# A change to a kernel

A Trainium2 kernel in raw Bass for eight cores. Each change is traced through the code before it is run; then its result is given, and at the end why.

## The inputs

From the reference program:

~~~python
kernel_name = 'mk_seq_preln_d1_jaxref_2048_846929'
def setup_inputs(seed: int = 0):
    np.random.seed(seed)
    _w = jnp.asarray
    def _L0_attn_setup():
        import jax, jax.numpy as jnp
        import numpy as np
        B, T, D, S = (4, 4096, 2048, 2048)
        EPS = 1e-05
        def _rmsnorm(x, w, eps):
            var = jnp.mean(jnp.square(x), axis=-1, keepdims=True)
            return x * jax.lax.rsqrt(var + eps) * w
        def _linear_scan(f, z):
            def step(h, fz):
                f_t, z_t = fz
                h = f_t * h + z_t
                return (h, h)
            h0 = jnp.zeros((f.shape[0], f.shape[2]), dtype=f.dtype)
            fT = jnp.swapaxes(f, 0, 1)
            zT = jnp.swapaxes(z, 0, 1)
            _, hs = jax.lax.scan(step, h0, (fT, zT))
            return jnp.swapaxes(hs, 0, 1)
        key = jax.random.key(seed)
        ks = jax.random.split(key, 10)
        sd = 1.0 / np.sqrt(D)
        ss = 1.0 / np.sqrt(S)
        return {'x': jax.random.normal(ks[0], (B, T, D), dtype=jnp.float32), 'rms_w': jnp.ones((D,), dtype=jnp.float32), 'Wf_w': jax.random.uniform(ks[1], (S, D), minval=-sd, maxval=sd, dtype=jnp.float32), 'Wf_b': jax.random.uniform(ks[2], (S,), minval=-sd, maxval=sd, dtype=jnp.float32), 'Wzg_w': jax.random.uniform(ks[3], (S, D), minval=-sd, maxval=sd, dtype=jnp.float32), 'Wz_w': jax.random.uniform(ks[4], (S, D), minval=-sd, maxval=sd, dtype=jnp.float32), 'Wga_w': jax.random.uniform(ks[5], (S, D), minval=-sd, maxval=sd, dtype=jnp.float32), 'Wgb_w': jax.random.uniform(ks[6], (S, D), minval=-sd, maxval=sd, dtype=jnp.float32), 'Wout_w': jax.random.uniform(ks[7], (D, S), minval=-ss, maxval=ss, dtype=jnp.float32), 'Wout_b': jax.random.uniform(ks[8], (D,), minval=-ss, maxval=ss, dtype=jnp.float32)}
    _L0_attn_in = _L0_attn_setup()
    def _L0_ffn_setup():
        import jax, jax.numpy as jnp
        import numpy as np
        TOPK = 2
        key = jax.random.key(seed)
        ks = jax.random.split(key, 6)
        B, T, H, S, r, ad = (2, 4096, 2048, 32, 16, 32)
        h = jax.random.normal(ks[0], (B, T, H), dtype=jnp.float32)
        Wr = jax.random.normal(ks[1], (S, H), dtype=jnp.float32) * 0.02
        U = jax.random.normal(ks[2], (S, H, r), dtype=jnp.float32) * 0.02
        V = jax.random.normal(ks[3], (S, r, H), dtype=jnp.float32) * 0.02
        attr = jax.random.normal(ks[4], (S, ad), dtype=jnp.float32) * 0.02
        Wa = jax.random.normal(ks[5], (1, ad), dtype=jnp.float32) * 0.02
        return {'h': h, 'Wr': Wr, 'U': U, 'V': V, 'attr': attr, 'Wa': Wa}
    _L0_ffn_in = _L0_ffn_setup()
    _d = {
        "L0_attn_x": _L0_attn_in["x"],
        "L0_attn_rms_w": _L0_attn_in["rms_w"],
        "L0_attn_Wf_w": _L0_attn_in["Wf_w"],
        "L0_attn_Wf_b": _L0_attn_in["Wf_b"],
        "L0_attn_Wzg_w": _L0_attn_in["Wzg_w"],
        "L0_attn_Wz_w": _L0_attn_in["Wz_w"],
        "L0_attn_Wga_w": _L0_attn_in["Wga_w"],
        "L0_attn_Wgb_w": _L0_attn_in["Wgb_w"],
        "L0_attn_Wout_w": _L0_attn_in["Wout_w"],
        "L0_attn_Wout_b": _L0_attn_in["Wout_b"],
        "L0_ffn_Wr": _L0_ffn_in["Wr"],
        "L0_ffn_U": _L0_ffn_in["U"],
        "L0_ffn_V": _L0_ffn_in["V"],
        "L0_ffn_attr": _L0_ffn_in["attr"],
        "L0_ffn_Wa": _L0_ffn_in["Wa"],
    }
    _x0 = _d["L0_attn_x"]
    _d["L0_attn_x"] = jax.random.normal(jax.random.fold_in(jax.random.key(seed), 1), (8, 2048, 2048), dtype=_x0.dtype)
    del _x0
    return _d
~~~

## The kernel

This version passes the check below. Parts that the changes do not touch are left out, as marked.

~~~python
import numpy as np
from contextlib import ExitStack
import concourse.bass as bass
import concourse.mybir as mybir
from concourse.bass_utils import run_bass_kernel_spmd
F32 = mybir.dt.float32
BF16 = mybir.dt.bfloat16
AF = mybir.ActivationFunctionType
ALU = mybir.AluOpType
AX = mybir.AxisListType
EPS = 1e-5
D = T = S = 2048
NE, R, AD = 32, 16, 32
KD = 16
NC = 16
NJ = 8
H = 512
GA, GB, ZG, Z, F = range(5)
A11, S3, A12, A22, S1, S2, S4 = range(7)
B11, T4, B21, B22, T1, T2, T3 = range(7)
BANK_A, BANK_D, BANK_B, BANK_C = range(4)
PRODUCTS = (("P1", A11, B11, BANK_A), ("P6", S2, T2, BANK_D), ("P7", S3, T3, BANK_B),
            ("P5", S1, T1, BANK_C), ("P2", A12, B21, BANK_A), ("P4", A22, T4, BANK_B),
            ("P3", S4, B22, BANK_C))
BANK_OF = {"11": BANK_A, "22": BANK_D, "21": BANK_B, "12": BANK_C}
STEPS = [(p, b, sc) for p, b in ((GA, 0), (GB, 0), (GA, 1), (GB, 1), (ZG, 0), (ZG, 1), (Z, 0), (Z, 1), (F, 0), (F, 1))
         for sc in range(2)]
NS = len(STEPS)
GROUPS = [(0, p, 1) for p in range(5)]
GROUPS += [(j, p, i) for j in range(1, NJ)
           for p, i in ((GA, 0), (GA, 1), (GB, 0), (GB, 1), (ZG, 0), (ZG, 1), (Z, 0), (F, 0), (Z, 1), (F, 1))]
NG = len(GROUPS)
WHEN = {key: g for g, key in enumerate(GROUPS)}
SET_OF = [5 + g if j == 0 else 5 * j + 5 + p for g, (j, p, i) in enumerate(GROUPS)]
NSET = SET_OF[-1] + 1
FIRST = {m: SET_OF.index(m) for m in range(5, NSET)}
LAST = {m: NG - 1 - SET_OF[::-1].index(m) for m in range(5, NSET)}
SUMS_IN = {FIRST[m] - (1 if m <= 10 or m % 5 == F else 2): m for m in range(6, NSET)}
def v_bank(c, n):
    return n if c >= NC - 3 else (4, 5, 6, 4)[n]
def step_bank(h):
    return 2 * ((h // 2) % 2) + h % 2
def base_of(g):
    return 4 * ((g + 1) % 2)
def quarter(step):
    return str(step[1] + 1) + str(step[2] + 1)
def tr_bank(c):
    return 4 + 2 * (c % 2)
def dve_blocks(c):
    return 8 * (c % 2)
class Signal:
    def __init__(self, sem, known, step=1):
        self.sem, self.known, self.step = sem, known, step
        self.n = 0
        self.table = {}
    def mark(self, *key):
        self.n += self.step
        self.table[key] = self.n
        return self.step
    def at(self, *key):
        return self.known[key] if self.known else self.step
def build_program():
    return emit_program(emit_program({})[1])[0]
def emit_program(tables):
    nc = bass.Bass("TRN2", target_bir_lowering=False)
    x_h = nc.dram_tensor("x", [T, D], F32, kind="ExternalInput")
    wp_h = nc.dram_tensor("wp", [5 * NJ * 128, 4096], F32, kind="ExternalInput")
    wo_h = nc.dram_tensor("wo", [4 * 128, KD * 512], F32, kind="ExternalInput")
    u_h = nc.dram_tensor("u", [128, KD * 512], F32, kind="ExternalInput")
    v_h = nc.dram_tensor("v", [128, 4 * D], F32, kind="ExternalInput")
    wr_h = nc.dram_tensor("wr", [128, KD * NE], F32, kind="ExternalInput")
    rmsfb_h = nc.dram_tensor("rmsfb", [128, 2 * KD], F32, kind="ExternalInput")
    woutb_h = nc.dram_tensor("woutb", [1, D], F32, kind="ExternalInput")
    attwa_h = nc.dram_tensor("attwa", [AD, NE + 128], F32, kind="ExternalInput")
    id_h = nc.dram_tensor("idm", [128, 128], F32, kind="ExternalInput")
    out_h = nc.dram_tensor("out", [T, D], F32, kind="ExternalOutput")
    wob_h = nc.dram_tensor("wob", [4 * 128, KD * 512], BF16, kind="Internal")
    ub_h = nc.dram_tensor("ub", [128, KD * 512], BF16, kind="Internal")
    vb_h = nc.dram_tensor("vb", [128, 4 * D], BF16, kind="Internal")
    gs_h = nc.dram_tensor("gs", [8 * 128, 14 * 256], BF16, kind="Internal")
    es = ExitStack()
    E = es.enter_context
    aop = E(nc.sbuf_tensor("aop", [128, 2 * 7 * 8 * H], BF16))
    wset = E(nc.sbuf_tensor("wset", [128, 3 * 7 * 1024], BF16))
    cu = E(nc.sbuf_tensor("cu", [128, 6 * H], F32))
    sg = E(nc.sbuf_tensor("sg", [128, 2 * 2 * 1024], BF16))
    og = E(nc.sbuf_tensor("og", [128, 2 * 2 * 1024], BF16))
    zb = E(nc.sbuf_tensor("zb", [128, 2 * 2 * 1024], BF16))
    fh = E(nc.sbuf_tensor("fh", [128, 4 * 1024], BF16))
    idbf = E(nc.sbuf_tensor("idbf", [128, 128], BF16))
    rmsfb = E(nc.sbuf_tensor("rmsfb_s", [128, 2 * KD], F32))
    wr_sb = E(nc.sbuf_tensor("wr_sb", [128, KD * NE], BF16))
    attwa = E(nc.sbuf_tensor("attwa_s", [AD, NE + 128], F32))
    bout3 = E(nc.sbuf_tensor("bout3", [128, 512], F32))
    awb = E(nc.sbuf_tensor("awb", [128, NE], F32))
    s0 = E(nc.sbuf_tensor("s0", [128, 2], BF16))
    stats = E(nc.sbuf_tensor("stats", [128, 2 * 24], F32))
    lnp = E(nc.sbuf_tensor("lnp", [128, NC * 12], F32))
    l2 = E(nc.sbuf_tensor("l2", [128, 2 * 8], F32))
    rt = E(nc.sbuf_tensor("rt", [128, 2 * 16], F32))
    top8 = E(nc.sbuf_tensor("top8", [128, 2 * 8], F32))
    zap = E(nc.sbuf_tensor("zap", [128, 2 * NE], F32))
    msk = E(nc.sbuf_tensor("msk", [128, 2 * NE], F32))
    pexp = E(nc.sbuf_tensor("pexp", [128, 2 * NE], F32))
    g0 = E(nc.sbuf_tensor("g0", [128, 2 * NE], F32))
    junk = E(nc.sbuf_tensor("junk", [128, 2 * NE], F32))
    ps = [E(nc.psum_tensor(f"ps{i}", [128, 512], F32)) for i in range(8)]
    rmsw, wfb = rmsfb[:, 0:KD], rmsfb[:, KD:2 * KD]
    def a_op(i, op):
        return aop[:, (i * 7 + op) * 8 * H:(i * 7 + op + 1) * 8 * H]
    def w_op(m, op):
        return wset[:, ((m % 3) * 7 + op) * 1024:((m % 3) * 7 + op + 1) * 1024]
    def c_u(g, k):
        return cu[:, ((g % 2) * 3 + k) * H:((g % 2) * 3 + k + 1) * H]
    def block_of(buf, i, q):
        off = (i * 2 + int(q[1]) - 1) * 1024 + (int(q[0]) - 1) * H
        return buf[:, off:off + H]
    def state_of(buf, i, b):
        return buf[:, (i * 2 + b) * 1024:(i * 2 + b + 1) * 1024]
    def fb_of(q):
        off = (int(q[1]) - 1) * 1024 + (int(q[0]) - 1) * H
        return fh[:, off:off + H]
# ... lines 123 to 127 left out
    u_sb = aop1[:, 8192:16384]
    v_sb = aop1[:, 16384:24576]
    h2t = [aop0[:, 24576:26624], aop0[:, 26624:28672]]
    x1 = [aop1[:, 24576:28672].bitcast(F32), cu[:, 0:2048], wset[:, 17408:21504].bitcast(F32),
          zb[:].bitcast(F32)]
    bout = [wset[:, 3584 + n * 1024:4608 + n * 1024].bitcast(F32) for n in range(3)] + [bout3[:]]
    gin = [wset[:, 0:3584], wset[:, 13312:16896]]
    h2 = [sg[:, 0:2048], wset[:, 11264:13312]]
    gu = [sg[:, 2048:2560], sg[:, 2560:3072]]
    xin2 = [wset[:, 7168:11264].bitcast(F32), fh[:].bitcast(F32)]
    gut = [cu[:, 2048:2304].bitcast(BF16), cu[:, 2304:2560].bitcast(BF16)]
    psb = [p[:].bitcast(BF16) for p in ps]
    sc_ps = ps[7][:, 0:NE]
    gut_ps = psb[7][:, 512:1024]
    signals = {}
    def signal(name, step=1):
        signals[name] = Signal(E(nc.semaphore(name)), tables.get(name, {}), step)
        return signals[name]
    rms_ld = signal("rms_ld", 16)
    att_ld = signal("att_ld", 16)
    idbf_ld = signal("idbf_ld", 16)
    wr_ld = signal("wr_ld", 16)
    x_ld = [signal(f"x_ld{b}", 16) for b in range(6)]
    w_ld = [signal(f"w_ld{s}", 16) for s in range(3)]
    cast_st = signal("cast_st", 16)
    g_st = [signal(f"g_st{b}", 16) for b in range(4)]
    wo_ld = [signal(f"wo_ld{n}", 16) for n in range(4)]
    uv_ld = [signal(f"uv_ld{n}", 16) for n in range(2)]
    b_ld = signal("b_ld", 16)
    g_ld = [signal(f"g_ld{b}", 16) for b in range(2)]
    x2_ld = [signal(f"x2_ld{b}", 16) for b in range(2)]
    h2t_ld = [signal(f"h2t_ld{b}", 16) for b in range(2)]
    out_st = [signal(f"out_st{b}", 16) for b in range(4)]
    pe_aw = signal("pe_aw")
    pe_tr = signal("pe_tr")
    pe_prod = signal("pe_prod")
    pe_wout = signal("pe_wout")
    pe_h2t = signal("pe_h2t")
    pe_route = signal("pe_route")
    pe_v = signal("pe_v")
    pool_xn = signal("pool_xn")
    act_aw = signal("act_aw")
    act_ln = signal("act_ln")
    act_ev = signal("act_ev")
    act_c1 = signal("act_c1")
    act_gate = signal("act_gate")
    act_bias = signal("act_bias")
    act_ln2 = signal("act_ln2")
    act_route = signal("act_route")
    dve_init = signal("dve_init")
    dve_ln = signal("dve_ln")
    dve_ev = signal("dve_ev")
    dve_ssum = signal("dve_ssum")
    dve_tsum = signal("dve_tsum")
    dve_u = signal("dve_u")
    dve_gate = signal("dve_gate")
    dve_x1 = signal("dve_x1")
    dve_ln2 = signal("dve_ln2")
    dve_route = signal("dve_route")
    dve_out = signal("dve_out")
    def pool_program(e):
        def load_w(m):
            if m in (3, 4, 5, 6, 7):
                e.wait_ge(pe_prod.sem, pe_prod.at("step", m - 3, 1, 1))
            elif m >= 8:
                e.wait_ge(pe_prod.sem, pe_prod.at(LAST[m - 3], "P3"))
            n = m if m < 5 else m - 5
            e.dma_start(out=wset[:, (m % 3) * 7168:(m % 3) * 7168 + 4096],
                        in_=wp_h[n * 128:(n + 1) * 128, :]).then_inc(w_ld[m % 3].sem, w_ld[m % 3].mark(m))
        def xn_of(c):
            w = lnp[:, c * 12:(c + 1) * 12]
            e.wait_ge(x_ld[c % 6].sem, x_ld[c % 6].at(c))
            e.wait_ge(act_ln.sem, act_ln.at("shift", c))
            if c >= 3:
                e.wait_ge(pe_tr.sem, pe_tr.at(c - 3))
            e.tensor_scalar(xn0[c % 3], xin0[c % 6], w[:, 7:8], w[:, 10:11], ALU.mult, ALU.add
                            ).then_inc(pool_xn.sem, pool_xn.mark(c))
        e.dma_start(out=idbf[:], in_=id_h[:, :]).then_inc(idbf_ld.sem, idbf_ld.mark("all"))
        e.wait_ge(x_ld[1].sem, x_ld[1].at(1))
        load_w(0)
# ... lines 208 to 213 left out
        for m in range(5, NSET):
            load_w(m)
            if m == 8:
                e.dma_start(out=wr_sb[:], in_=wr_h[:, :]).then_inc(wr_ld.sem, wr_ld.mark("all"))
            if 12 <= m < 28 and m % 4 == 0:
                q = (m - 12) // 4
# ... lines 220 to 223 left out
            if m == 32:
                e.dma_start(out=vb_h[:, :], in_=v_h[:, :]).then_inc(cast_st.sem, cast_st.mark("all"))
    def sync_program(e):
        def load_x(c):
            if c >= 6:
                e.wait_ge(pool_xn.sem, pool_xn.at(c - 6))
            e.dma_start(out=xin0[c % 6], in_=x_h[c * 128:(c + 1) * 128, :]
                        ).then_inc(x_ld[c % 6].sem, x_ld[c % 6].mark(c))
        for c in range(NC):
            load_x(c)
        gs_v = gs_h.ap().rearrange("(q p) (k t) -> p q k t", p=128, t=256)
        for j in range(NJ - 1):
            for i in range(2):
                for b in range(2):
                    e.wait_ge(dve_gate.sem, dve_gate.at(j, i, "gated", b))
                    e.dma_start(out=gs_v[:, 4 * i:4 * i + 4, 2 * j + b, :],
                                in_=state_of(og, i, b).rearrange("p (q t) -> p q t", q=4)
                                ).then_inc(g_st[2 * i + b].sem, g_st[2 * i + b].mark(j))
        for b in range(2):
            e.wait_ge(g_st[b].sem, g_st[b].at(NJ - 2))
        e.wait_ge(pe_prod.sem, pe_prod.at(LAST[NSET - 3], "P3"))
        load_g(e, 0)
        e.dma_start(out=wset[:, 3584:6656].bitcast(F32), in_=woutb_h[:, 0:1536].to_broadcast([128, 1536])
                    ).then_inc(b_ld.sem, b_ld.mark("012"))
        e.dma_start(out=bout[3], in_=woutb_h[:, 1536:2048].to_broadcast([128, 512])
                    ).then_inc(b_ld.sem, b_ld.mark("all"))
        e.wait_ge(pe_prod.sem, pe_prod.at(LAST[NSET - 2], "P3"))
        load_x2(e, 0)
        e.wait_ge(pe_prod.sem, pe_prod.at(NG - 1, "P3"))
        e.dma_start(out=wo_sb[3], in_=wob_h[384:512, :]).then_inc(wo_ld[3].sem, wo_ld[3].mark("all"))
        e.dma_start(out=u_sb, in_=ub_h[:, :]).then_inc(uv_ld[0].sem, uv_ld[0].mark("all"))
        e.wait_ge(dve_gate.sem, dve_gate.at(NJ - 1, 1, "gated", 1))
        load_x2(e, 1)
        load_g(e, 1)
        e.dma_start(out=v_sb, in_=vb_h[:, :]).then_inc(uv_ld[1].sem, uv_ld[1].mark("all"))
        def h2t_dma(c):
            e.wait_ge(act_ln2.sem, act_ln2.at("h2", c))
            e.wait_ge(dve_ln2.sem, dve_ln2.at("h2", c))
            if c >= 2:
                e.wait_ge(pe_route.sem, pe_route.at(c - 2, "hu"))
            e.dma_start_transpose(out=h2t[c % 2].rearrange("p (k t) -> p k t", k=KD), in_=h2[c % 2]
                                  ).then_inc(h2t_ld[c % 2].sem, h2t_ld[c % 2].mark(c))
        for c in range(NC):
            if c + 2 < NC:
                e.wait_ge(dve_x1.sem, dve_x1.at(c, 3))
                load_x2(e, c + 2)
            if c < NC - 2:
                h2t_dma(c)
            if c % 2 == 1 and c // 2 + 2 < 8:
                e.wait_ge(pe_wout.sem, pe_wout.at(c, 3))
                if c == 3:
                    for b in range(2, 4):
                        e.wait_ge(g_st[b].sem, g_st[b].at(NJ - 2))
                load_g(e, c // 2 + 2)
            if c >= 2:
                store_out(e, c - 2)
        store_out(e, NC - 2)
        for n in range(4):
            e.wait_ge(dve_out.sem, dve_out.at(NC - 1, n))
            e.dma_start(out=out_h[(NC - 1) * 128:NC * 128, n * 512:(n + 1) * 512],
                        in_=x1[(NC - 1) % 4][:, n * 512:(n + 1) * 512]
                        ).then_inc(out_st[(NC - 1) % 4].sem, out_st[(NC - 1) % 4].mark(NC - 1))
        for c in range(NC - 4, NC):
            e.wait_ge(out_st[c % 4].sem, out_st[c % 4].at(c))
    def load_x2(e, c):
        e.dma_start(out=xin2[c % 2], in_=x_h[c * 128:(c + 1) * 128, :]
                    ).then_inc(x2_ld[c % 2].sem, x2_ld[c % 2].mark(c))
    def load_g(e, q):
        e.dma_start(out=gin[q % 2], in_=gs_h[q * 128:(q + 1) * 128, :]
                    ).then_inc(g_ld[q % 2].sem, g_ld[q % 2].mark(q))
    def store_out(e, c):
        e.wait_ge(dve_out.sem, dve_out.at(c, 3))
        e.dma_start(out=out_h[c * 128:(c + 1) * 128, :], in_=x1[c % 4]
                    ).then_inc(out_st[c % 4].sem, out_st[c % 4].mark(c))
    def wait_evac(e, c):
        if dve_blocks(c):
            e.wait_ge(dve_ev.sem, dve_ev.at(c))
        e.wait_ge(act_ev.sem, act_ev.at(c, KD - 1))
    def tensor_program(e):
        def transpose_x(c):
            e.wait_ge(pool_xn.sem, pool_xn.at(c))
            if c >= 2:
                wait_evac(e, c - 2)
            for k in range(KD):
                ins = e.transpose(psb[tr_bank(c) + k // 8][:, (k % 8) * 128:(k % 8 + 1) * 128],
                                  xn0[c % 3][:, k * 128:(k + 1) * 128], idbf[:])
            ins.then_inc(pe_tr.sem, pe_tr.mark(c))
        def step(h):
            p, b, sc = STEPS[h]
            if b == 0 and sc == 0:
                e.wait_ge(w_ld[p % 3].sem, w_ld[p % 3].at(p))
            if h >= 4:
                free(0, STEPS[h - 4][0], 0, quarter(STEPS[h - 4]))
            out = ps[step_bank(h)][:]
            for k in range(KD):
                ins = e.matmul(out, w_op(p, ((B11, T4), (B21, B22))[k // 8][sc])[:, (k % 8) * 128:(k % 8 + 1) * 128],
                               a_op(0, ((A11, A12), (S3, A22))[b][k // 8])[:, (k % 8) * H:(k % 8 + 1) * H],
                               start=(k == 0), stop=(k == KD - 1))
            ins.then_inc(pe_prod.sem, pe_prod.mark("step", p, b, sc))
        def product(g, name, op, wop, bank):
            j, p, i = GROUPS[g]
            m = SET_OF[g]
            out = ps[base_of(g) + bank][:]
            for kk in range(8):
                ins = e.matmul(out, w_op(m, wop)[:, kk * 128:(kk + 1) * 128],
                               a_op(i, op)[:, kk * H:(kk + 1) * H],
                               start=(kk == 0 and name in ("P1", "P6", "P7", "P5")), stop=(kk == 7),
                               skip_group_check=True)
            ins.then_inc(pe_prod.sem, pe_prod.mark(g, name))
        def free(j, p, i, q):
            if p in (GA, ZG, F):
                e.wait_ge(act_gate.sem, act_gate.at(j, p, i, q))
            else:
                e.wait_ge(dve_gate.sem, dve_gate.at(j, p, i, q))
        def bank_free(g, q):
            if g == 1:
                h = NS - 4 + BANK_OF[q]
                free(0, STEPS[h][0], 0, quarter(STEPS[h]))
            elif g >= 2:
                free(*GROUPS[g - 2], q)
        e.wait_ge(idbf_ld.sem, idbf_ld.at("all"))
        for c in range(4):
            transpose_x(c)
        for h in range(NS):
# ... lines 348 to 351 left out
            if h == 17:
                e.wait_ge(att_ld.sem, att_ld.at("all"))
                wait_evac(e, NC - 1)
                e.matmul(ps[7][:, 0:NE], attwa[:, NE:NE + 128], attwa[:, 0:NE], start=True, stop=True
                         ).then_inc(pe_aw.sem, pe_aw.mark("all"))
            if 4 + h < NC:
                transpose_x(4 + h)
        for g in range(NG):
            j, p, i = GROUPS[g]
            m = SET_OF[g]
            for name, op, wop, bank in PRODUCTS:
                if name == "P1":
# ... lines 364 to 367 left out
                    bank_free(g, "11")
                elif name == "P6":
                    e.wait_ge(dve_tsum.sem, dve_tsum.at(m, "T2"))
                    if g in (0, 5):
                        e.wait_ge(dve_ssum.sem, dve_ssum.at(i, "S2"))
                    bank_free(g, "22")
                elif name == "P7":
                    e.wait_ge(dve_tsum.sem, dve_tsum.at(m, "T3"))
                    if g in (0, 5):
                        e.wait_ge(dve_ssum.sem, dve_ssum.at(i, "S3"))
                    bank_free(g, "21")
                elif name == "P5":
                    if g == 0:
                        e.wait_ge(act_aw.sem, act_aw.at("all"))
                    bank_free(g, "12")
                elif name == "P2":
                    e.wait_ge(act_c1.sem, act_c1.at(g))
                elif name == "P4":
                    e.wait_ge(dve_tsum.sem, dve_tsum.at(m, "T4"))
                    e.wait_ge(dve_u.sem, dve_u.at(g, "u3"))
                elif name == "P3":
                    if g in (0, 5):
                        e.wait_ge(dve_ssum.sem, dve_ssum.at(i, "S4"))
                    e.wait_ge(dve_u.sem, dve_u.at(g, "22"))
                product(g, name, op, wop, bank)
        e.wait_ge(wr_ld.sem, wr_ld.at("all"))
        def transpose_gu(c):
            e.wait_ge(dve_route.sem, dve_route.at(c, "gu"))
            for k in range(4):
                ins = e.transpose(gut_ps[:, k * 128:(k + 1) * 128], gu[c % 2][:, k * 128:(k + 1) * 128], idbf[:])
            ins.then_inc(pe_route.sem, pe_route.mark(c, "gut"))
        def v_of(c, ns):
            e.wait_ge(act_route.sem, act_route.at(c, "gut"))
            for n in ns:
                if c == NC - 3:
                    e.wait_ge(dve_x1.sem, dve_x1.at(NC - 1, n))
                elif c > NC - 3:
                    e.wait_ge(dve_out.sem, dve_out.at(c - 1, n))
                elif n == 3:
                    e.wait_ge(dve_out.sem, dve_out.at(c, 0))
                for k in range(4):
                    ins = e.matmul(ps[v_bank(c, n)][:], gut[c % 2][:, k * 128:(k + 1) * 128],
                                   v_sb[:, k * D + n * 512:k * D + (n + 1) * 512],
                                   start=(k == 0), stop=(k == 3))
                ins.then_inc(pe_v.sem, pe_v.mark(c, n))
        def transpose_h2(c):
            e.wait_ge(act_ln2.sem, act_ln2.at("h2", c))
            e.wait_ge(dve_ln2.sem, dve_ln2.at("h2", c))
            e.wait_ge(dve_out.sem, dve_out.at(NC - 4, 3))
            for k in range(KD):
                ins = e.transpose(psb[4 + k // 8][:, (k % 8) * 128:(k % 8 + 1) * 128],
                                  h2[c % 2][:, k * 128:(k + 1) * 128], idbf[:])
            ins.then_inc(pe_h2t.sem, pe_h2t.mark(c))
        def scores_and_u(c):
            if c < NC - 2:
                e.wait_ge(h2t_ld[c % 2].sem, h2t_ld[c % 2].at(c))
                if c >= 1:
                    e.wait_ge(dve_out.sem, dve_out.at(c - 1, 2))
            else:
                e.wait_ge(dve_ln2.sem, dve_ln2.at("h2t", c))
                e.wait_ge(act_ln2.sem, act_ln2.at("h2t", c))
            if c >= 1:
                e.wait_ge(dve_route.sem, dve_route.at(c - 1, "gu"))
            ht = h2t[c % 2]
            for k in range(KD):
                ins = e.matmul(sc_ps, ht[:, k * 128:(k + 1) * 128], wr_sb[:, k * NE:(k + 1) * NE],
                               start=(k == 0), stop=(k == KD - 1))
            ins.then_inc(pe_route.sem, pe_route.mark(c, "sc"))
            for k in range(KD):
                ins = e.matmul(ps[6][:], ht[:, k * 128:(k + 1) * 128], u_sb[:, k * 512:(k + 1) * 512],
                               start=(k == 0), stop=(k == KD - 1))
            ins.then_inc(pe_route.sem, pe_route.mark(c, "hu"))
        for c in range(NC - 1):
            wout(e, c, 0)
            wout(e, c, 1)
            if c >= 2:
                transpose_gu(c - 2)
            wout(e, c, 2)
            if c == 2:
                e.wait_ge(uv_ld[1].sem, uv_ld[1].at("all"))
            if c >= 2:
                v_of(c - 2, range(4))
            wout(e, c, 3)
            if c == 1:
                e.wait_ge(uv_ld[0].sem, uv_ld[0].at("all"))
            if c >= 1:
                scores_and_u(c - 1)
        wout(e, NC - 1, 0)
        transpose_gu(NC - 3)
        wout(e, NC - 1, 1)
        transpose_h2(NC - 2)
        wout(e, NC - 1, 2)
        wout(e, NC - 1, 3)
        scores_and_u(NC - 2)
        v_of(NC - 3, range(4))
        transpose_h2(NC - 1)
        transpose_gu(NC - 2)
        v_of(NC - 2, range(1))
        scores_and_u(NC - 1)
        v_of(NC - 2, range(1, 3))
        transpose_gu(NC - 1)
        v_of(NC - 2, range(3, 4))
        v_of(NC - 1, range(4))
    def wout(e, c, n):
        if c == 0:
            e.wait_ge(wo_ld[n].sem, wo_ld[n].at("all"))
        if c % 2 == 0 and n == 0:
            e.wait_ge(g_ld[(c // 2) % 2].sem, g_ld[(c // 2) % 2].at(c // 2))
        e.wait_ge(act_bias.sem, act_bias.at(c, n))
        gt = gin[(c // 2) % 2]
        for k in range(KD):
            if k == KD - 2 and n == 0 and c in (0, 8):
                e.wait_ge(dve_gate.sem, dve_gate.at(NJ - 1, c // 8, "gated", 1))
            if k < KD - 2:
                tokens = gt[:, k * 256 + (c % 2) * 128:k * 256 + (c % 2 + 1) * 128]
            else:
                tokens = state_of(og, c // 8, k - KD + 2)[:, (c % 8) * 128:(c % 8 + 1) * 128]
            ins = e.matmul(ps[n][:], tokens,
                           wo_sb[n][:, k * 512:(k + 1) * 512], start=False, stop=(k == KD - 1),
                           skip_group_check=True)
        ins.then_inc(pe_wout.sem, pe_wout.mark(c, n))
    def scalar_program(e):
        def scale_of(c):
            w = lnp[:, c * 12:(c + 1) * 12]
            e.wait_ge(dve_ln.sem, dve_ln.at("stat", c))
            e.activation(w[:, 4:6], w[:, 2:4], AF.Ln).then_inc(act_ln.sem, act_ln.mark("ln", c))
            e.wait_ge(act_ln.sem, act_ln.at("ln", c))
            e.activation(w[:, 6:8], w[:, 4:6], AF.Exp, scale=-0.5).then_inc(act_ln.sem, act_ln.mark("rs", c))
            e.wait_ge(act_ln.sem, act_ln.at("rs", c))
            e.activation(w[:, 9:11], w[:, 6:8], AF.Identity, scale=w[:, 11:12]
                         ).then_inc(act_ln.sem, act_ln.mark("shift", c))
        def evac_of(c):
            i, half, t0 = c // 8, (c // 4) % 2, (c % 4) * 128
            e.wait_ge(pe_tr.sem, pe_tr.at(c))
            for k in range(dve_blocks(c), KD):
                dst = a_op(i, (A11, A12, S3, A22)[2 * half + k // 8])
                e.activation(dst[:, (k % 8) * H + t0:(k % 8) * H + t0 + 128],
                             psb[tr_bank(c) + k // 8][:, (k % 8) * 128:(k % 8 + 1) * 128], AF.Identity,
                             scale=rmsw[:, k:k + 1]).then_inc(act_ev.sem, act_ev.mark(c, k))
        def bias_of(c, n):
            if c > 0:
                e.wait_ge(dve_x1.sem, dve_x1.at(c - 1, n))
            e.activation(ps[n][:], bout[n], AF.Identity,
                         bias=lnp[:, c * 12 + 9:c * 12 + 10]).then_inc(act_bias.sem, act_bias.mark(c, n))
        def gate_of(j, p, i, q, bank):
            if p == F:
                blk = 2 * j + int(q[1]) - 1
                if (j, i) != (0, 0):
                    jp, ip = (j, 0) if i else (j - 1, 1)
                    e.wait_ge(dve_gate.sem, dve_gate.at(jp, ip, "scan", int(q[1]) - 1))
                e.activation(fb_of(q), bank[:], AF.Sigmoid, bias=wfb[:, blk:blk + 1]
                             ).then_inc(act_gate.sem, act_gate.mark(j, p, i, q))
                return
            if p == ZG:
                e.wait_ge(dve_gate.sem, dve_gate.at(j, GB, i, q))
            elif j > 0:
                e.wait_ge(dve_gate.sem, dve_gate.at(j - 1, Z, i, q))
            elif i == 1:
                e.wait_ge(pe_tr.sem, pe_tr.at(NC - 1))
            e.activation(block_of(sg, i, q), bank[:], AF.Silu if p == GA else AF.Sigmoid
                         ).then_inc(act_gate.sem, act_gate.mark(j, p, i, q))
        def group_gate(g, q):
            if q == "11":
                e.wait_ge(pe_prod.sem, pe_prod.at(g, "P2"))
            else:
                e.wait_ge(dve_u.sem, dve_u.at(g, q))
            gate_of(*GROUPS[g], q, ps[base_of(g) + BANK_OF[q]])
        e.dma_start(out=rmsfb[:], in_=rmsfb_h[:, :]).then_inc(rms_ld.sem, rms_ld.mark("all"))
        e.dma_start(out=attwa[:], in_=attwa_h[:, :]).then_inc(att_ld.sem, att_ld.mark("all"))
        e.wait_ge(dve_init.sem, dve_init.at("junk"))
        e.activation(junk[:, 1:2], junk[:, 0:1], AF.Exp)
        for c in range(5):
            scale_of(c)
            if c == 1:
                e.wait_ge(rms_ld.sem, rms_ld.at("all"))
            if c >= 1:
                evac_of(c - 1)
        for h in range(NS):
# ... lines 546 to 550 left out
            if sc == 1 and p in (GA, ZG, F):
                for k in (h - 1, h):
                    e.wait_ge(pe_prod.sem, pe_prod.at("step", *STEPS[k]))
                    gate_of(0, p, 0, quarter(STEPS[k]), ps[step_bank(k)])
        e.wait_ge(pe_aw.sem, pe_aw.at("all"))
        e.activation(awb[:], ps[7][:, 0:NE], AF.Sigmoid).then_inc(act_aw.sem, act_aw.mark("all"))
        for g in range(NG):
            gates = GROUPS[g][1] in (GA, ZG, F)
# ... lines 559 to 562 left out
            if g == NG - 2:
                for n in range(3):
                    if n == 0:
                        e.wait_ge(cast_st.sem, cast_st.at("all"))
                        e.wait_ge(pe_prod.sem, pe_prod.at(NG - 3, "P3"))
                    e.dma_start(out=wo_sb[n], in_=wob_h[n * 128:(n + 1) * 128, :]
                                ).then_inc(wo_ld[n].sem, wo_ld[n].mark("all"))
            if gates:
                group_gate(g, "22")
                group_gate(g, "11")
                if g == NG - 1:
                    e.wait_ge(b_ld.sem, b_ld.at("all"))
                    for q in ("22", "11", "21", "12"):
                        e.wait_ge(dve_gate.sem, dve_gate.at(NJ - 1, Z, 1, q))
# ... lines 577 to 580 left out
        def h2_of(c):
            w = l2[:, (c % 2) * 8:(c % 2 + 1) * 8]
            e.wait_ge(dve_ln2.sem, dve_ln2.at("stat", c))
            e.activation(w[:, 3:4], w[:, 2:3], AF.Ln).then_inc(act_ln2.sem, act_ln2.mark("ln", c))
            e.wait_ge(act_ln2.sem, act_ln2.at("ln", c))
            e.activation(w[:, 4:5], w[:, 3:4], AF.Exp, scale=-0.5).then_inc(act_ln2.sem, act_ln2.mark("rs", c))
            e.wait_ge(act_ln2.sem, act_ln2.at("rs", c))
            e.activation(w[:, 5:6], w[:, 6:7], AF.Identity, scale=w[:, 4:5]
                         ).then_inc(act_ln2.sem, act_ln2.mark("shift", c))
            e.wait_ge(act_ln2.sem, act_ln2.at("shift", c))
            if c >= 2:
                e.wait_ge(h2t_ld[c % 2].sem, h2t_ld[c % 2].at(c - 2))
            e.activation(h2[c % 2][:, 0:1024], x1[c % 4][:, 0:1024], AF.Identity,
                         bias=w[:, 5:6], scale=w[:, 4:5]).then_inc(act_ln2.sem, act_ln2.mark("h2", c))
        def gut_of(c):
            e.wait_ge(pe_route.sem, pe_route.at(c, "gut"))
            if c >= 2:
                e.wait_ge(pe_v.sem, pe_v.at(c - 2, 3))
            e.activation(gut[c % 2], gut_ps, AF.Identity).then_inc(act_route.sem, act_route.mark(c, "gut"))
        def h2t_of(c):
            e.wait_ge(pe_h2t.sem, pe_h2t.at(c))
            if c >= 2:
                e.wait_ge(pe_route.sem, pe_route.at(c - 2, "hu"))
            e.activation(h2t[c % 2][:, 1024:2048], psb[5], AF.Identity
                         ).then_inc(act_ln2.sem, act_ln2.mark("h2t", c))
        def exp_of(c):
            r = rt[:, (c % 2) * 16:(c % 2 + 1) * 16]
            e.wait_ge(dve_route.sem, dve_route.at(c, "msk"))
            e.activation(pexp[:, (c % 2) * NE:(c % 2 + 1) * NE], sc_ps, AF.Exp,
                         bias=r[:, 0:1], accum_out=r[:, 1:2]).then_inc(act_route.sem, act_route.mark(c, "exp"))
        for c in range(NC - 1):
            if c >= 1:
                bias_of(c, 3)
            bias_of(c + 1, 0)
            bias_of(c + 1, 1)
            if c >= 2:
                gut_of(c - 2)
            bias_of(c + 1, 2)
            h2_of(c)
            if c >= 1:
                exp_of(c - 1)
        bias_of(NC - 1, 3)
        gut_of(NC - 3)
        h2t_of(NC - 2)
        h2_of(NC - 1)
        exp_of(NC - 2)
        h2t_of(NC - 1)
        gut_of(NC - 2)
        exp_of(NC - 1)
        gut_of(NC - 1)
    def vector_program(e):
        def stats_of(c):
            w = lnp[:, c * 12:(c + 1) * 12]
            st = stats[:, (c % 2) * 24:(c % 2 + 1) * 24]
            x = xin0[c % 6]
            e.wait_ge(x_ld[c % 6].sem, x_ld[c % 6].at(c))
            for q in range(4):
                e.bn_stats(st[:, 6 * q:6 * q + 6], x[:, q * 512:(q + 1) * 512]
                           ).then_inc(dve_ln.sem, dve_ln.mark("bns", c, q))
            e.wait_ge(dve_ln.sem, dve_ln.n)
            e.bn_aggr(w[:, 0:2], st).then_inc(dve_ln.sem, dve_ln.mark("aggr", c))
            e.wait_ge(dve_ln.sem, dve_ln.n)
            e.tensor_scalar(w[:, 3:4], w[:, 1:2], 1.0 + EPS, EPS * EPS, ALU.mult, ALU.add
                            ).then_inc(dve_ln.sem, dve_ln.mark("var", c))
            e.tensor_scalar_add(w[:, 2:3], w[:, 1:2], EPS).then_inc(dve_ln.sem, dve_ln.mark("var1", c))
            e.tensor_scalar_mul(w[:, 11:12], w[:, 0:1], -1.0).then_inc(dve_ln.sem, dve_ln.mark("stat", c))
        def evac_of(c):
            i, half, t0 = c // 8, (c // 4) % 2, (c % 4) * 128
            if not dve_blocks(c):
                return
            dst = a_op(i, S3 if half else A11).rearrange("p (k t) -> p k t", k=8)[:, :, t0:t0 + 128]
            e.wait_ge(pe_tr.sem, pe_tr.at(c))
            e.tensor_tensor(dst, psb[tr_bank(c)].rearrange("p (k t) -> p k t", k=8),
                            rmsw[:, 0:8].rearrange("p (k o) -> p k o", o=1).to_broadcast([128, 8, 128]),
                            ALU.mult).then_inc(dve_ev.sem, dve_ev.mark(c))
        def s_sums_12(i):
            wait_evac(e, 8 * i + 6)
            wait_evac(e, 8 * i + 7)
            e.wait_ge(pool_xn.sem, pool_xn.at(NC - 1))
            e.tensor_tensor(a_op(i, S1), a_op(i, S3), a_op(i, A22), ALU.add
                            ).then_inc(dve_ssum.sem, dve_ssum.mark(i, "S1"))
            e.wait_ge(dve_ssum.sem, dve_ssum.n)
            e.tensor_tensor(a_op(i, S2), a_op(i, S1), a_op(i, A11), ALU.subtract
                            ).then_inc(dve_ssum.sem, dve_ssum.mark(i, "S2"))
            e.wait_ge(dve_ssum.sem, dve_ssum.n)
        def s_sums_34(i):
            if i == 0:
                e.wait_ge(pe_prod.sem, pe_prod.at("step", F, 1, 1))
            e.tensor_tensor(a_op(i, S3), a_op(i, A11), a_op(i, S3), ALU.subtract
                            ).then_inc(dve_ssum.sem, dve_ssum.mark(i, "S3"))
            e.tensor_tensor(a_op(i, S4), a_op(i, A12), a_op(i, S2), ALU.subtract
                            ).then_inc(dve_ssum.sem, dve_ssum.mark(i, "S4"))
        def t_sums(m):
            e.wait_ge(w_ld[m % 3].sem, w_ld[m % 3].at(m))
            e.tensor_tensor(w_op(m, T1), w_op(m, T4), w_op(m, B11), ALU.subtract).then_inc(dve_tsum.sem, dve_tsum.mark(m, "T1"))
            e.tensor_tensor(w_op(m, T3), w_op(m, B22), w_op(m, T4), ALU.subtract).then_inc(dve_tsum.sem, dve_tsum.mark(m, "T3"))
            e.wait_ge(dve_tsum.sem, dve_tsum.n)
            e.tensor_tensor(w_op(m, T2), w_op(m, B22), w_op(m, T1), ALU.subtract).then_inc(dve_tsum.sem, dve_tsum.mark(m, "T2"))
            e.wait_ge(dve_tsum.sem, dve_tsum.n)
            e.tensor_tensor(w_op(m, T4), w_op(m, B21), w_op(m, T2), ALU.subtract).then_inc(dve_tsum.sem, dve_tsum.mark(m, "T4"))
        def gate_of(j, p, i, q, bank):
            if j == 0 and i == 1:
                e.wait_ge(pe_tr.sem, pe_tr.at(NC - 1))
            if p == GB:
# ... lines 685 to 687 left out
                dst = block_of(og, i, q)
            else:
                e.wait_ge(act_gate.sem, act_gate.at(j, ZG, i, q))
                dst = block_of(zb, i, q)
            e.tensor_tensor(dst, bank[:], block_of(sg, i, q), ALU.mult
                            ).then_inc(dve_gate.sem, dve_gate.mark(j, p, i, q))
        def group_gate(g, q):
            if q == "11":
                e.wait_ge(pe_prod.sem, pe_prod.at(g, "P2"))
            else:
                e.wait_ge(dve_u.sem, dve_u.at(g, q))
            gate_of(*GROUPS[g], q, ps[base_of(g) + BANK_OF[q]])
        def scan(j, i, b):
            e.wait_ge(act_gate.sem, act_gate.at(j, F, i, "2" + str(b + 1)))
            e.wait_ge(act_gate.sem, act_gate.at(j, F, i, "1" + str(b + 1)))
            e.wait_ge(dve_gate.sem, dve_gate.n)
            e.tensor_tensor_scan(fh[:, (2 + b) * 1024:(3 + b) * 1024], fh[:, b * 1024:(b + 1) * 1024],
                                 state_of(zb, i, b), s0[:, b:b + 1] if i else 0.0, ALU.mult, ALU.add
                                 ).then_inc(dve_gate.sem, dve_gate.mark(j, i, "scan", b))
        def gated(j, i, b):
            e.wait_ge(dve_gate.sem, dve_gate.at(j, i, "scan", b))
            hb = fh[:, (2 + b) * 1024:(3 + b) * 1024]
            if i == 0:
                e.tensor_copy(s0[:, b:b + 1], hb[:, 1023:1024]).then_inc(dve_gate.sem, dve_gate.mark(j, i, "state", b))
            e.tensor_tensor(state_of(og, i, b), state_of(og, i, b), hb, ALU.mult
                            ).then_inc(dve_gate.sem, dve_gate.mark(j, i, "gated", b))
        e.memset(junk[:], 0.0).then_inc(dve_init.sem, dve_init.mark("junk"))
        for c in range(5):
            stats_of(c)
            if c == 2:
                e.wait_ge(rms_ld.sem, rms_ld.at("all"))
            if c >= 2:
                evac_of(c - 1)
# ... lines 721 to 736 left out
        for g in range(NG):
# ... lines 738 to 740 left out
            c1, u2, u3 = c_u(g, 0), c_u(g, 1), c_u(g, 2)
            jp, pp, ip = GROUPS[g - 1] if g > 0 else (0, F, 0)
            after = pp == F
            e.wait_ge(pe_prod.sem, pe_prod.at(g, "P6"))
# ... lines 745 to 771 left out
            if g == 2:
                s_sums_34(0)
            if p == F:
                scan(j, i, 0)
        lnp3 = lnp[:].rearrange("p (c w) -> p c w", w=12)
        e.tensor_scalar_add(lnp3[:, :, 8:9], lnp3[:, :, 6:7], 1.0).then_inc(dve_ln.sem, dve_ln.mark("one"))
        scan(NJ - 1, 1, 1)
        gated(NJ - 1, 1, 0)
        gated(NJ - 1, 1, 1)
        e.wait_ge(dve_ln.sem, dve_ln.at("one"))
        def x1_of(c, n):
            cols = slice(n * 512, (n + 1) * 512)
            st = stats[:, (c % 2) * 24:(c % 2 + 1) * 24]
            if n == 0:
                e.wait_ge(x2_ld[c % 2].sem, x2_ld[c % 2].at(c))
                if c >= 4:
                    e.wait_ge(out_st[c % 4].sem, out_st[c % 4].at(c - 4))
            e.wait_ge(pe_wout.sem, pe_wout.at(c, n))
            e.scalar_tensor_tensor(x1[c % 4][:, cols], xin2[c % 2][:, cols],
                                   lnp[:, c * 12 + 8:c * 12 + 9], ps[n][:], ALU.mult, ALU.add
                                   ).then_inc(dve_x1.sem, dve_x1.mark(c, n))
            e.wait_ge(dve_x1.sem, dve_x1.at(c, n))
            e.bn_stats(st[:, 6 * n:6 * n + 6], x1[c % 4][:, cols]
                       ).then_inc(dve_ln2.sem, dve_ln2.mark("bns", c, n))
        for c in range(NC - 1):
            x1_of(c, 0)
            x1_of(c, 1)
            x1_of(c, 2)
            if c >= 2:
                add_v(e, c - 2)
            x1_of(c, 3)
            norm2(e, c)
            if c >= 1:
                route_head(e, c - 1)
                route_tail(e, c - 1)
        x1_of(NC - 1, 0)
        x1_of(NC - 1, 1)
        h2t_half(e, NC - 2)
        x1_of(NC - 1, 2)
        x1_of(NC - 1, 3)
        norm2(e, NC - 1)
        route_head(e, NC - 2)
        route_tail(e, NC - 2)
        h2t_half(e, NC - 1)
        add_v(e, NC - 3)
        route_head(e, NC - 1)
        route_tail(e, NC - 1)
        add_v(e, NC - 2)
        add_v(e, NC - 1)
    def norm2(e, c):
        st = stats[:, (c % 2) * 24:(c % 2 + 1) * 24]
        w = l2[:, (c % 2) * 8:(c % 2 + 1) * 8]
        e.wait_ge(dve_ln2.sem, dve_ln2.n)
        if c >= 2:
            e.wait_ge(act_ln2.sem, act_ln2.at("h2", c - 2))
        e.bn_aggr(w[:, 0:2], st).then_inc(dve_ln2.sem, dve_ln2.mark("aggr", c))
        e.wait_ge(dve_ln2.sem, dve_ln2.n)
        e.tensor_scalar_add(w[:, 2:3], w[:, 1:2], EPS).then_inc(dve_ln2.sem, dve_ln2.mark("var", c))
        e.tensor_scalar_mul(w[:, 6:7], w[:, 0:1], -1.0).then_inc(dve_ln2.sem, dve_ln2.mark("stat", c))
        e.wait_ge(act_ln2.sem, act_ln2.at("shift", c))
        if c >= 2:
            e.wait_ge(h2t_ld[c % 2].sem, h2t_ld[c % 2].at(c - 2))
        e.tensor_scalar(h2[c % 2][:, 1024:2048], x1[c % 4][:, 1024:2048], w[:, 4:5], w[:, 5:6],
                        ALU.mult, ALU.add).then_inc(dve_ln2.sem, dve_ln2.mark("h2", c))
    def h2t_half(e, c):
        e.wait_ge(pe_h2t.sem, pe_h2t.at(c))
        if c >= 2:
            e.wait_ge(pe_route.sem, pe_route.at(c - 2, "hu"))
        e.tensor_copy(h2t[c % 2][:, 0:1024], psb[4]).then_inc(dve_ln2.sem, dve_ln2.mark("h2t", c))
    def route_head(e, c):
        b = c % 2
        r = rt[:, b * 16:(b + 1) * 16]
        t8, zp, mk = top8[:, b * 8:(b + 1) * 8], zap[:, b * NE:(b + 1) * NE], msk[:, b * NE:(b + 1) * NE]
        e.wait_ge(pe_route.sem, pe_route.at(c, "sc"))
        e.max(out=t8, in_=sc_ps).then_inc(dve_route.sem, dve_route.mark(c, "max"))
        e.wait_ge(dve_route.sem, dve_route.n)
        e.tensor_scalar_mul(r[:, 0:1], t8[:, 0:1], -1.0).then_inc(dve_route.sem, dve_route.mark(c, "negm"))
        e.memset(t8[:, 2:8], -1e30).then_inc(dve_route.sem, dve_route.mark(c, "two"))
        e.wait_ge(dve_route.sem, dve_route.n)
        e.match_replace(out=zp, in_to_replace=t8, in_values=sc_ps, imm_value=-1e30
                        ).then_inc(dve_route.sem, dve_route.mark(c, "zap"))
        e.wait_ge(dve_route.sem, dve_route.n)
        e.tensor_tensor(mk, zp, sc_ps, ALU.not_equal).then_inc(dve_route.sem, dve_route.mark(c, "msk"))
    def route_tail(e, c):
        b = c % 2
        r = rt[:, b * 16:(b + 1) * 16]
        mk, px, gg, jk = (t[:, b * NE:(b + 1) * NE] for t in (msk, pexp, g0, junk))
        e.wait_ge(dve_route.sem, dve_route.n)
        e.wait_ge(act_route.sem, act_route.at(c, "exp"))
        e.scalar_tensor_tensor(gg, px, 1.0, mk, ALU.mult, ALU.mult, accum_out=r[:, 2:3]
                               ).then_inc(dve_route.sem, dve_route.mark(c, "g0"))
        e.wait_ge(dve_route.sem, dve_route.n)
        e.scalar_tensor_tensor(jk, gg, 1.0, awb[:], ALU.mult, ALU.mult, accum_out=r[:, 3:4]
                               ).then_inc(dve_route.sem, dve_route.mark(c, "gaw"))
        e.scalar_tensor_tensor(r[:, 4:5], r[:, 1:2], 1e-8, r[:, 2:3], ALU.mult, ALU.add
                               ).then_inc(dve_route.sem, dve_route.mark(c, "den"))
        e.wait_ge(dve_route.sem, dve_route.n)
        e.reciprocal(r[:, 5:6], r[:, 4:5]).then_inc(dve_route.sem, dve_route.mark(c, "rec"))
        e.wait_ge(dve_route.sem, dve_route.n)
        e.tensor_scalar(r[:, 6:7], r[:, 3:4], r[:, 5:6], 0.2, ALU.mult, ALU.mult
                        ).then_inc(dve_route.sem, dve_route.mark(c, "gate"))
        e.wait_ge(dve_route.sem, dve_route.n)
        e.tensor_scalar(r[:, 7:8], r[:, 6:7], 0.9, r[:, 5:6], ALU.add, ALU.mult
                        ).then_inc(dve_route.sem, dve_route.mark(c, "rf"))
        e.wait_ge(dve_route.sem, dve_route.n)
        e.wait_ge(pe_route.sem, pe_route.at(c, "hu"))
        if c >= 2:
            e.wait_ge(pe_route.sem, pe_route.at(c - 2, "gut"))
        e.scalar_tensor_tensor(gu[b].rearrange("p (e r) -> p e r", r=R),
                               ps[6][:].rearrange("p (e r) -> p e r", r=R), r[:, 7:8],
                               gg.rearrange("p (e o) -> p e o", o=1).to_broadcast([128, NE, R]),
                               ALU.mult, ALU.mult).then_inc(dve_route.sem, dve_route.mark(c, "gu"))
    def add_v(e, c):
        for n in range(4):
            cols = slice(n * 512, (n + 1) * 512)
            e.wait_ge(pe_v.sem, pe_v.at(c, n))
            e.tensor_tensor(x1[c % 4][:, cols], x1[c % 4][:, cols], ps[v_bank(c, n)][:], ALU.add
                            ).then_inc(dve_out.sem, dve_out.mark(c, n))
    with es, nc.Block() as block:
        block.gpsimd(pool_program)
        block.scalar(scalar_program)
        block.sync(sync_program)
        block.tensor(tensor_program)
        block.vector(vector_program)
    return nc, {name: s.table for name, s in signals.items()}
def host_layouts(ins):
    order = ("Wga_w", "Wgb_w", "Wzg_w", "Wz_w", "Wf_w")
    f32 = lambda name: np.asarray(ins[name], dtype=np.float32)
    wp = np.empty((NJ, 5, 128, 2, 2, 8, 128), dtype=np.float32)
    for pr, name in enumerate(order):
        W = f32(f"L0_attn_{name}").reshape(NJ, 2, 128, 2, 8, 128)
        wp[:, pr] = W.transpose(0, 5, 3, 1, 4, 2)
    wp = wp.reshape(5 * NJ * 128, 4096)
    wo = np.ascontiguousarray(f32("L0_attn_Wout_w").reshape(4, 512, KD, 128).transpose(0, 3, 2, 1)
                              ).reshape(4 * 128, KD * 512)
# ... lines 907 to 918 left out
def kernel(**ins):
    x = np.asarray(ins["L0_attn_x"], dtype=np.float32)
    B = x.shape[0]
# ... lines 922 to 932 left out
~~~

## The check

Each version is built for the chip and then run in the instruction-level simulator with its race detector on. The run must end, and the outputs must be finite and agree with the reference within bounds. A version can fail by a data race, a semaphore race, a deadlock, NaN or inf, wrong values, a read of memory that it has not written, or a refusal by the build. The simulator fills memory that was never written with NaN and refuses most reads of bytes that still belong to an earlier tile.

## Change 1, to the kernel above

~~~diff
--- before.py
+++ after.py
@@ -157,6 +157,7 @@
     g_ld = [signal(f"g_ld{b}", 16) for b in range(2)]
     x2_ld = [signal(f"x2_ld{b}", 16) for b in range(2)]
     h2t_ld = [signal(f"h2t_ld{b}", 16) for b in range(2)]
+    gut_ld = [signal(f"gut_ld{b}", 16) for b in range(2)]
     out_st = [signal(f"out_st{b}", 16) for b in range(4)]
     pe_aw = signal("pe_aw")
     pe_tr = signal("pe_tr")
@@ -255,7 +256,6 @@
         e.wait_ge(dve_gate.sem, dve_gate.at(NJ - 1, 1, "gated", 1))
         load_x2(e, 1)
         load_g(e, 1)
-        e.dma_start(out=v_sb, in_=vb_h[:, :]).then_inc(uv_ld[1].sem, uv_ld[1].mark("all"))
         def h2t_dma(c):
             e.wait_ge(act_ln2.sem, act_ln2.at("h2", c))
             e.wait_ge(dve_ln2.sem, dve_ln2.at("h2", c))
@@ -263,12 +263,22 @@
                 e.wait_ge(pe_route.sem, pe_route.at(c - 2, "hu"))
             e.dma_start_transpose(out=h2t[c % 2].rearrange("p (k t) -> p k t", k=KD), in_=h2[c % 2]
                                   ).then_inc(h2t_ld[c % 2].sem, h2t_ld[c % 2].mark(c))
+        def gut_dma(c):
+            e.wait_ge(dve_route.sem, dve_route.at(c, "gu"))
+            if c >= 2:
+                e.wait_ge(pe_v.sem, pe_v.at(c - 2, 3))
+            e.dma_start_transpose(out=gut[c % 2].rearrange("p (k t) -> p k t", k=4), in_=gu[c % 2]
+                                  ).then_inc(gut_ld[c % 2].sem, gut_ld[c % 2].mark(c))
         for c in range(NC):
             if c + 2 < NC:
                 e.wait_ge(dve_x1.sem, dve_x1.at(c, 3))
                 load_x2(e, c + 2)
             if c < NC - 2:
                 h2t_dma(c)
+            if c == 0:
+                e.dma_start(out=v_sb, in_=vb_h[:, :]).then_inc(uv_ld[1].sem, uv_ld[1].mark("all"))
+            if 1 <= c < NC - 2:
+                gut_dma(c - 1)
             if c % 2 == 1 and c // 2 + 2 < 8:
                 e.wait_ge(pe_wout.sem, pe_wout.at(c, 3))
                 if c == 3:
@@ -397,7 +407,10 @@
                 ins = e.transpose(gut_ps[:, k * 128:(k + 1) * 128], gu[c % 2][:, k * 128:(k + 1) * 128], idbf[:])
             ins.then_inc(pe_route.sem, pe_route.mark(c, "gut"))
         def v_of(c, ns):
-            e.wait_ge(act_route.sem, act_route.at(c, "gut"))
+            if c < NC - 3:
+                e.wait_ge(gut_ld[c % 2].sem, gut_ld[c % 2].at(c))
+            else:
+                e.wait_ge(act_route.sem, act_route.at(c, "gut"))
             for n in ns:
                 if c == NC - 3:
                     e.wait_ge(dve_x1.sem, dve_x1.at(NC - 1, n))
@@ -440,22 +453,20 @@
         for c in range(NC - 1):
             wout(e, c, 0)
             wout(e, c, 1)
-            if c >= 2:
-                transpose_gu(c - 2)
             wout(e, c, 2)
+            wout(e, c, 3)
             if c == 2:
                 e.wait_ge(uv_ld[1].sem, uv_ld[1].at("all"))
             if c >= 2:
                 v_of(c - 2, range(4))
-            wout(e, c, 3)
             if c == 1:
                 e.wait_ge(uv_ld[0].sem, uv_ld[0].at("all"))
             if c >= 1:
                 scores_and_u(c - 1)
         wout(e, NC - 1, 0)
-        transpose_gu(NC - 3)
         wout(e, NC - 1, 1)
         transpose_h2(NC - 2)
+        transpose_gu(NC - 3)
         wout(e, NC - 1, 2)
         wout(e, NC - 1, 3)
         scores_and_u(NC - 2)
@@ -613,15 +624,13 @@
                 bias_of(c, 3)
             bias_of(c + 1, 0)
             bias_of(c + 1, 1)
-            if c >= 2:
-                gut_of(c - 2)
             bias_of(c + 1, 2)
             h2_of(c)
             if c >= 1:
                 exp_of(c - 1)
         bias_of(NC - 1, 3)
+        h2t_of(NC - 2)
         gut_of(NC - 3)
-        h2t_of(NC - 2)
         h2_of(NC - 1)
         exp_of(NC - 2)
         h2t_of(NC - 1)
@@ -797,10 +806,10 @@
             x1_of(c, 0)
             x1_of(c, 1)
             x1_of(c, 2)
+            x1_of(c, 3)
+            norm2(e, c)
             if c >= 2:
                 add_v(e, c - 2)
-            x1_of(c, 3)
-            norm2(e, c)
             if c >= 1:
                 route_head(e, c - 1)
                 route_tail(e, c - 1)
@@ -875,7 +884,9 @@
                         ).then_inc(dve_route.sem, dve_route.mark(c, "rf"))
         e.wait_ge(dve_route.sem, dve_route.n)
         e.wait_ge(pe_route.sem, pe_route.at(c, "hu"))
-        if c >= 2:
+        if 2 <= c < NC - 1:
+            e.wait_ge(gut_ld[c % 2].sem, gut_ld[c % 2].at(c - 2))
+        elif c == NC - 1:
             e.wait_ge(pe_route.sem, pe_route.at(c - 2, "gut"))
         e.scalar_tensor_tensor(gu[b].rearrange("p (e r) -> p e r", r=R),
                                ps[6][:].rearrange("p (e r) -> p e r", r=R), r[:, 7:8],
~~~

### Trace

1. The hunks in order.
- `gut_ld`: two new semaphores, step 16.
- The `v_sb` load moves on the SP queue from before the `c` loop to after `h2t_dma(0)`.
- `gut_dma(c)`: an SP DMA transpose from `gu[c % 2]` to `gut[c % 2]`, called as `gut_dma(c - 1)` for c = 1..13.
- `v_of`: waits `gut_ld` for c < 13, `act_route` "gut" for 13..15.
- PE loop: `transpose_gu` removed, `wout(e, c, 3)` ahead of `v_of`. PE tail: `transpose_gu(NC - 3)` now after `transpose_h2(NC - 2)`.
- ACT: loop `gut_of` removed. Tail: `h2t_of(NC - 2)` now ahead of `gut_of(NC - 3)`.
- DVE loop: `x1_of(c, 3)` and `norm2` ahead of `add_v(e, c - 2)`.
- `route_tail`: the WAR wait on `gu` becomes `gut_ld` for 2 <= c < 15, and stays `pe_route` "gut" for 15.

2. Keys and trips. `gut_dma` runs for 0..12. `v_of` asks `gut_ld` for 0..12. `route_tail` asks `gut_ld.at(c-2)` for c = 2..14, that is 0..12. `transpose_gu` and `gut_of` remain for 13, 14, 15; `route_tail(15)` asks `pe_route.at(13, "gut")`, which is marked. Every key exists.

3. Is the new transpose legal and correctly laid out? `gu` is [128, 512] bf16 in `sg`; `gut` is `cu[:, 2048:2304]` as bf16, 512 elements, viewed as 4 blocks of 128. Block k receives columns k*128.. of `gu` transposed, the shape `v_of` reads with `gut[c % 2][:, k * 128:(k + 1) * 128]`. The Trainium skill's conditions are HWDGE, an SBUF destination, a 2-byte dtype, a partition count in multiples of 16 and 32-byte alignment; all hold. Its warning on silent corruption concerns transposes from different streams; `h2t_dma` and `gut_dma` both issue from SP, one stream. Closed.

4. Does `gut_ld` race? c = 0: slot 0 reaches 16. `gut_dma(2)` first waits `pe_v.at(0, 3)`, and PE issued that matmul after `gut_ld[0] >= 16`. So only one DMA is in flight per semaphore. The DVE wait in `route_tail(2)` for 16 precedes `gu(2)`, which precedes `gut_dma(2)`. The middle trip 6 and last trip 12 repeat this at 64 and 112. No later increment can meet an earlier wait.

5. WAR on the buffers. `gu[0]` is rewritten by `route_tail(2)` after `gut_ld.at(0)`. `route_tail(13)` waits `gut_ld.at(11)`, 14 waits for 12, and 15 waits PE's transpose 13. `gut[1]`: `gut_of(13)` waits `pe_v.at(11, 3)`; `gut_of(14)` waits `pe_v.at(12, 3)`. Ordered.

6. The moved `v_sb` load. Its region `aop1[8192:24576]` does not meet `x1[0]` at 24576. The load is later on the same queue, so earlier waits still precede it. PE waits `uv_ld[1]` at c == 2, before `v_of(0)`. Neither `h2t_dma(0)` nor the first scores needs V. No cycle here.

7. Is there a cycle in the loop? Trip c = 2. PE: wout(2, 0..3), then `v_of(0)` on `gut_ld.at(0)`. SP issues that in trip 1 after `dve_route.at(0, "gu")`, which DVE makes in trip 1 from scores 0, issued by PE in trip 1. DVE trip 2: x1(2, 0..3), `norm2(2)` needing ACT "shift" 2, then `add_v(0)`. ACT reaches `h2_of(2)` through biases that need only x1(2, 0..2). SP trip 2: x2(4), h2t 2, gut 1 (DVE trip 2), `store_out(0)`. Trip 8 has the same shape. Trip 13: `gut_dma(12)` needs `gu(12)` of DVE trip 13 and `pe_v(10, 3)`; `store_out(11)` then feeds x1(15, 0). Every edge points backward.

8. PSUM in the loop, with the ACT hop gone. `v_of(c)` writes banks 4, 5, 6, 4. Bank 6 was read by `gu(c)`, and `gut_ld.at(c)` follows `dve_route.at(c, "gu")`. Bank 4 was read by `add_v(c - 1)` n = 3, ahead of `gu(c)` on DVE, whose queue is strict FIFO. The next scores write bank 7, last read by `exp_of(c - 2)` and the DVE head, both before `gu`. Nothing uses `gut_ps` in the loop now. Closed.

9. The tail, where `gut_ps` is live. `sc_ps = ps[7][:, 0:NE]` and `gut_ps = psb[7][:, 512:1024]` share bank 7 over all 128 partitions. PE now issues wout(15, 0), wout(15, 1), `transpose_h2(14)`, `transpose_gu(13)`, wout(15, 2), wout(15, 3), `scores_and_u(14)`. ACT issues bias(15, 3), `h2t_of(14)`, `gut_of(13)`, `h2_of(15)`.
Question: what holds the score matmuls of chunk 14 on bank 7 until ACT's `gut_of(13)` has read bank 7?

10. The waits of `scores_and_u(14)` are `dve_ln2.at("h2t", 14)`, `act_ln2.at("h2t", 14)` and `dve_route.at(13, "gu")`. Before the change ACT ran `gut_of(13)` and then `h2t_of(14)`, so on a FIFO engine the ACT "h2t" mark implied the bank read was done. Now that mark is made before `gut_of(13)`. The two wouts between them wait `act_bias.at(15, 2)` and `at(15, 3)`, both earlier on ACT. `h2t_half(14)` on DVE waits PE marks only. `dve_route.at(13, "gu")` precedes the transpose itself. The wait that would cover it, `act_route.at(13, "gut")`, stands in `v_of(13)`, after the scores. Nothing orders the two.

11. Do disjoint columns excuse it? fp32 columns 0..31 against 256..511 touch different bytes. The Trainium skill says a TensorE write and a ScalarE read in one bank and quadrant collide even at disjoint columns, and that guards go by bank and quadrant. The two wouts, 32 matmuls, probably leave time for the ACT read on a usual schedule, but this is no ordering. `route_head(14)` on DVE, reading `sc_ps`, is likewise unordered with `gut_of(13)`.

12. The other tail pairs. `v_of(14, range(1))` waits `act_route.at(14, "gut")` before `scores_and_u(15)`, so that pair is ordered. `transpose_gu(14)` waits `gu(14)`, which follows `exp_of(14)`, after `gut_of(13)` on ACT. `transpose_gu(15)` waits `gu(15)`, after both score readers. Only chunk 13's pair lost its order. The tail's waits form no cycle: `gu(13)` completes in DVE trip 14, ahead of x1(15, 0).

13. Forecast: values and progress hold, and the DMA path is ordered. The one fault is the unordered bank 7 pair, ACT `gut_of(13)` against PE's score matmuls of chunk 14, made by the swapped ACT tail. A detector that goes by bank reports it as a data race; one that goes by bytes or by actual overlap might not.

Verdict before the run: it fails with a data race (chance of passing: 27 in 100).

### Result

The version failed with a data race.

~~~text
PsumBankConflict: PSUM bank conflict (core 0): PE WRITE(ps7) and the earlier Activation READ(ps7) both use PSUM bank 7, partitions 0-31, and nothing orders them: the earlier instruction is Activation instruction #654 and engine PE is only synchronized with Activation instructions through #653.
Prior Instruction I-1607 : ACT Activation out=[dt.bfloat16@cu_set+4608:[[6144, 128], [1, 512]]] in=[dt.bfloat16@ps7_set+512:[[1024, 128], [1, 512]], 0, 1, 0] func=ActivationFunctionType.Identity  update:S[act_route]++1
Current Instruction I-9442 :  PE Matmult out=[dt.float32@ps7_set:[[512, 128], [1, 32]]] in=[dt.bfloat16@wr_sb_set:[[512, 128], [1, 32]], dt.bfloat16@aop_set+24576:[[57344, 128], [1, 128]]] start_tensor_calc=True stop_tensor_calc=False tile_size=(128, 128) tile_position=(0, 0) 
~~~

## Trying a fix

Steps 9 and 10 found this. The `ps7_set+512` read, Activation #654, is `gut_of(13)`; PE's `start_tensor_calc=True` score matmul of chunk 14 is ordered only through #653. The explicit wait on `act_route` "gut" guards the scores while keeping the earlier `h2t_of(14)`.

~~~diff
--- before.py
+++ after.py
@@ -440,4 +440,5 @@
                 e.wait_ge(dve_ln2.sem, dve_ln2.at("h2t", c))
                 e.wait_ge(act_ln2.sem, act_ln2.at("h2t", c))
+                e.wait_ge(act_route.sem, act_route.at(c - 1, "gut"))
             if c >= 1:
                 e.wait_ge(dve_route.sem, dve_route.at(c - 1, "gu"))
~~~

PE now starts the chunk 14 scores only after `gut_of(13)` has completed, and `route_head(14)` follows through the score mark. The risk is a cycle, but `gut_of(13)` needs only `transpose_gu(13)`, V of chunk 11 and earlier ACT work, all ahead of these scores. For chunk 15 the wait repeats one already made in `v_of(14, range(1))`. A second fault hidden in the tail remains possible, though the other bank 7 pairs are ordered. Chance of passing: 91 in 100.

The patched version passed the check.

The pass confirms that the wait orders the chunk 14 scores after `gut_of(13)` with no deadlock; the patched version was not run on a chip. The patch cures the fault and gives up only the overlap of that bank read with the scores. For chunk 15 the wait adds nothing, and the first wait in `v_of(13)` is now already met. Putting `gut_of(NC - 3)` back before `h2t_of(NC - 2)` would be another place to mend, untested.

## Why change 1 failed

The deciding rule, from the Trainium skill's PSUM page and the message, is that accesses of two engines to one bank and quadrant conflict, even at disjoint columns, when nothing orders them. Before the change, PE's wait on `act_ln2.at("h2t", c)` protected these scores, because ACT ran the bank read first. By that page a chip is harmed if the accesses meet: `PSUM_COLLISION` and wrong reads. The two `wout` calls between make a meeting less likely.

The trace in hindsight. The forecast was right. Steps 9 and 10 decided it, with the true pair and the lost ACT order.

Step 6 is false in "Its region `aop1[8192:24576]`": `v_sb` is `aop1[16384:24576]`, and 8192 starts `u_sb`.

Step 7 is false in "biases that need only x1(2, 0..2)": `bias_of(2, 3)` in that trip waits x1(1, 3). There is still no cycle.

Step 5 lists `gut_of(14)` under `gut[1]`, but it writes `gut[0]`; the wait named is the right one. Step 8 changes its index at `exp_of(c - 2)`: with `c` the argument of `v_of(c)`, the next scores are those of chunk c + 1, and bank 7's last ACT reader is `exp_of(c)`, which still precedes `gu(c)`.

Step 11 is false in "likewise unordered with `gut_of(13)`". DVE runs `norm2(15)` before `route_head(14)`, and it waits `act_ln2.at("shift", 15)`, which ACT makes after `gut_of(13)`. So the pair of ACT and PE was the one to mend, and the patched version passed with that pair alone ordered.

The first result settles step 13's doubt: the checker goes by bank.

To carry over. When a change reorders two instructions on one engine, list the waits elsewhere on the later one's mark that silently covered the earlier one, and test PSUM pairs by bank and quadrant, not by columns.
